# A change to a kernel

A Trainium2 kernel in Tile. Each change is traced through the code before it is run; then its result is given, and at the end why.

## The inputs

From the reference program:

~~~python
kernel_name = 'mk_xattn_ffn_d2_seqx_r8_12bbb5'
~~~

The reference program's inputs, by name, type and shape:

~~~text
x: float32 [4, 512, 128]
ctx_1024: float32 [4, 32, 128]
L0_xattn_ln_m_g: float32 [128]
L0_xattn_ln_m_b: float32 [128]
L0_xattn_ln_l_g: float32 [128]
L0_xattn_ln_l_b: float32 [128]
L0_xattn_Wq: float32 [128, 1024]
L0_xattn_Wkv: float32 [128, 2048]
L0_xattn_Wout: float32 [1024, 128]
L0_ffn_router_w: float32 [128, 8]
L0_ffn_router_b: float32 [8]
L0_ffn_w1: float32 [8, 128, 1024]
L0_ffn_w2: float32 [8, 512, 128]
L1_xattn_w_q: float32 [128, 128]
L1_xattn_w_kv: float32 [128, 16]
L1_xattn_w_concat: float32 [128, 128]
L1_ffn_Wr: float32 [128, 8]
L1_ffn_Wg: float32 [8, 128, 256]
L1_ffn_Wu: float32 [8, 128, 256]
L1_ffn_Wd: float32 [8, 256, 128]
~~~

## The kernel

This version passes the check below. Parts that the changes do not touch are left out, as marked.

~~~python
from contextlib import ExitStack
import numpy as np
import concourse.bass as bass
import concourse.tile as tile
from concourse import mybir
from concourse._compat import with_exitstack
F32 = mybir.dt.float32
F32R = mybir.dt.float32r
I32 = mybir.dt.int32
BF16 = mybir.dt.bfloat16
AF = mybir.ActivationFunctionType
ALU = mybir.AluOpType
AX = mybir.AxisListType
PSUM = bass.MemoryType.PSUM
DRAM = bass.MemoryType.DRAM
B, S, D = 4, 512, 128
H, DH = 16, 64
CK = 32
NT = S // 128
AHEAD = 6
# ... lines 21 to 41 stand in the diff
for _k, _w in (
    ("id", 128), ("one", 128),
    ("m16", 16), ("desc", 8), ("tri", 64), ("s128", 20), ("j", 128), ("tok", 24), ("slot", 40), ("sel", 128), ("u", 128), ("e0", 1), ("e64", 1),
):
    _C[_k] = slice(_n, _n + _w)
    _n += _w
C_N, C_A = _n, _C["sel"].start
def const_array():
# ... lines 50 to 52 left out
    c[:, _C["one"]] = 1.0
# ... lines 54 to 56 left out
    for h in range(4):
        c[64 + h, _C["sel"].start + h * CK : _C["sel"].start + (h + 1) * CK] = 1.0
# ... lines 59 to 66 left out
class Ordered:
    class Engine:
        def __init__(self, tc, eng):
            self.tc, self.eng, self.last = tc, eng, None
        def __getattr__(self, k):
            f = getattr(self.eng, k)
            def call(*a, **kw):
                r = f(*a, **kw)
                ins = getattr(r, "ins", None)
                if ins is not None:
                    if self.last is not None:
                        self.tc.add_manual_dep(
                            ins, self.last.name,
                            mybir.DependencyInfo(mybir.DependencyClass.NoSync, mybir.DependencyReason.DATA),
                            reason="kept in the order of calls",
                        )
                    self.last = ins
                return r
            return call
    def __init__(self, tc, nc, engines):
        self._nc = nc
        for e in engines:
            setattr(self, e, Ordered.Engine(tc, getattr(nc, e)))
    def __getattr__(self, k):
        return getattr(self._nc, k)
# ... lines 92 to 95 left out
):
    nc = tc.nc
    E = ctx.enter_context
    ET = mybir.EngineType
    pass
    one = E(tc.tile_pool(name="one", bufs=1))
    p2 = E(tc.tile_pool(name="p2", bufs=2))
    dr = E(tc.tile_pool(name="dr", bufs=1, space=DRAM))
    psS = E(tc.tile_pool(name="psS", bufs=3, space=PSUM))
    psC = E(tc.tile_pool(name="psC", bufs=2, space=PSUM))
    psV = E(tc.tile_pool(name="psV", bufs=1, space=PSUM))
    psM = E(tc.tile_pool(name="psM", bufs=2, space=PSUM))
    def bank(pool, tag):
        return pool.tile([128, 512], F32, name=f"ps{tag}", tag=tag)
    fill = [(psM, "m")]
    def fbank():
        return bank(*fill[0])
    now = [0]
    todo = {}
    def at(hs, f, *args):
        assert hs >= now[0]
        todo.setdefault(hs, []).append((lambda: f(*args)) if args else f)
    def later(k, f, *args):
        at(now[0] + k, f, *args)
    def tick():
        q = todo.get(now[0], [])
        while q:
            q.pop(0)()
        todo.pop(now[0], None)
        now[0] += 1
    def drain():
        while todo:
            tick()
# ... lines 129 to 149 left out
    def bc(ap, shape):
        return ap.to_broadcast(shape)
    def rsqrt(v, n):
        y = p2.tile([128, NT], F32, name="ln_rs", tag="ln_rs")[:, :n]
        t = p2.tile([128, NT], F32, name="ln_t", tag="ln_t")[:, :n]
        nc.vector.tensor_copy(t, v.bitcast(I32))
        nc.vector.tensor_scalar(y.bitcast(I32), t, -0.5, 1597463007.0, ALU.mult, ALU.add)
        for _ in range(3):
            nc.vector.scalar_tensor_tensor(t, y, -0.5, y, ALU.mult, ALU.mult)
            nc.vector.tensor_tensor(t, t, v, ALU.mult)
            nc.vector.scalar_tensor_tensor(y, t, 1.5, y, ALU.add, ALU.mult)
        return y
    def layer_norm(dst, src, n, twice=False):
        st = {}
        def stats():
            t = p2.tile([128, NT, 6], F32, name="ln_st", tag="ln_st")
            mv = p2.tile([128, NT, 2], F32, name="ln_mv", tag="ln_mv")
            for i in range(n):
                nc.vector.bn_stats(t[:, i, :], src[:, i, :])
            for i in range(n):
                nc.vector.bn_aggr(mv[:, i, :], t[:, i, :])
            ve = p2.tile([128, NT], F32, name="ln_ve", tag="ln_ve")
            if twice:
                nc.vector.tensor_scalar(ve[:, :n], mv[:, :n, 1], 1.0 + EPS, EPS * EPS, ALU.mult, ALU.add)
            else:
                nc.vector.tensor_scalar(ve[:, :n], mv[:, :n, 1], EPS, None, ALU.add)
            st["mv"], st["rs"] = mv, rsqrt(ve[:, :n], n)
        def apply():
            mv, rs = st["mv"], st["rs"]
            if "exp" not in mark and "coarse" in mark:
                nb = p2.tile([128, NT], F32, name="ln_nb", tag="ln_ve")
                nc.vector.scalar_tensor_tensor(nb[:, :n], mv[:, :n, 0], -1.0, rs, ALU.mult, ALU.mult)
                for i in range(n):
                    nc.scalar.activation(dst[:, i, :], src[:, i, :], AF.Identity, bias=nb[:, i : i + 1], scale=rs[:, i : i + 1])
                return
            for i in range(n):
                ins = nc.vector.tensor_scalar(
                    dst[:, i, :], src[:, i, :], mv[:, i, 0:1], rs[:, i : i + 1],
                    ALU.subtract, ALU.mult,
                )
# ... lines 190 to 195 stand in the diff
            nc.tensor.transpose(ps[:, i * 128 : (i + 1) * 128], z[:, i, :], ident)
        return ps
    xs = one.tile([128, B * NT, 128], F32, name="xs")
    cst = one.tile([128, C_A], F32, name="cst")
    def load_x(b):
        ld = nc.sync.dma_start(xs[:, b * NT : (b + 1) * NT, :], x[b].rearrange("(t p) d -> p t d", p=128))
        if b:
            held(ld, "third")
    cx = one.tile([128, NT, 128], F32, name="cx", tag="rec")[:, 0:1, :]
# ... lines 205 to 207 left out
    ident, ones = cst[:, _C["id"]], cst[:, _C["one"]]
    ones32 = ones[:, 0:32]
    gb = one.tile([128, 4], F32, name="gb")
    for i, p in enumerate((llg, llb, lmg, lmb)):
        (nc.sync if i < 2 else nc.gpsimd).dma_start(gb[:, i : i + 1], p.rearrange("(p o) -> p o", o=1))
    rws = one.tile([128, NE], F32, name="rws")
    rbs = one.tile([128, NE], F32, name="rbs")
    wrs = one.tile([128, NE], F32, name="wrs")
# ... lines 216 to 221 stand in the diff
    Wt = [(whi[:, i, :], wlo[:, i, :]) for i in range(3)]
    NS = 4
    big = one.tile([128, NS * 4096], F32R, name="big")
    stk = big.rearrange("p (s k i c) -> p s k i c", s=NS, k=4, i=2)
    RA, RB, LA, LB = ([stk[:, s, k] for s in range(NS)] for k in range(4))
    Ahi = one.tile([128, B, H, CK], F32R, name="Ahi")
    Alo = one.tile([128, B, H, CK], F32R, name="Alo")
    vcz = [one.tile([128, H, DH], F32, name=f"vcz{i}") for i in range(2)]
    vcd = dr.tile([B, CK, H, DH], F32, name="vcd")
    dens = [dr.tile([4, 512], F32, name=f"den{i}") for i in range(2)]
    with tc.tile_pool(name="raw", bufs=1) as raw:
# ... lines 233 to 239 left out
        def split_w(i, c, eng, key=None):
            ins = nc.scalar.copy(whi[:, i, c], wraw[:, i, c])
            if key:
                held(ins, key)
            sub_hi(eng, wlo[:, i, c], wraw[:, i, c], whi[:, i, c])
        lat, V, mcx = {}, {}, {}
        def prep_batch(b):
            z = one.tile([128, NT, 128], F32, name="lnz", tag="lnz")
            n1 = layer_norm(z, xs[:, b * NT : (b + 1) * NT, :], NT, True)
            st = {}
            def tr():
                st["ps"] = transposed(z)
            def ev():
                hi = p2.tile([128, 512], F32R, name="lathi", tag="lathi")
# ... lines 254 to 263 left out
        def proj_q(b, pr):
            s = (b * 8 + pr) % NS
            sl = slice(pr * 128, pr * 128 + 128)
            ra, rb_ = RA[s], RB[s]
# ... lines 268 to 315 left out
        def prep_ctx():
# ... lines 317 to 319 left out
            ch = raw.tile([128, 128], F32R, name="ch")
# ... lines 321 to 323 left out
            def tr():
# ... lines 325 to 377 left out
                def f():
                    ps = bank(psC, "c")
                    for i in range(n):
                        mm(ps[:, i * (z - a) * CK : (i + 1) * (z - a) * CK], lat[b][0][:, (t + i) * 128 : (t + i) * 128 + 128],
                           Ahi[:, b, a:z, :].rearrange("p h k -> p (h k)"))
                    nc.vector.tensor_reduce(
                        m[:, a:z, t : t + n].rearrange("p h t -> p t h"),
                        ps[:, 0 : n * (z - a) * CK].rearrange("p (t h k) -> p t h k", t=n, k=CK), AX.X, ALU.max, negate=True
                    )
# ... lines 387 to 394 left out
                def f():
                    ps = bank(psC, "c")
                    mm(ps, RA[s][:, i, t * 128 : t * 128 + 128], LA[s][:, i, :])
                    nc.vector.tensor_reduce(mc[:, i, t : t + 1], ps, AX.X, ALU.max, negate=True)
# ... lines 399 to 417 left out
        acc, osb, P4, half, psvs = {}, {}, {}, {}, {}
        def s_tile(b, pr, i, kt):
            s = (b * 8 + pr) % NS
            ps = bank(psS, "s")
            ks = slice(kt * 128, kt * 128 + 128)
# ... lines 423 to 425 left out
            P = pP.tile([128, 512], F32, name="P", tag="P")
            mark["exp"] = nc.scalar.activation(P, ps, AF.Exp, scale=DH ** -0.5)
            return P
        def ctx_tile(b, g):
# ... lines 430 to 435 left out
            P = p2.tile([128, 512], F32, name="P4", tag="P4")
# ... lines 437 to 443 left out
                a = pA.tile([128, 512], F32, name="acc", tag="acc")
# ... lines 445 to 451 left out
        def av(b, pr, kt, Ps):
# ... lines 453 to 456 left out
            for i in range(2):
                hh = (pr % 2) * 2 + i
                mm(psv[i * 64 : i * 64 + 64, :], v[:, kt, hh * 64 : hh * 64 + 64], Ps[i], kt == 0, False)
            for i in range(2):
                accum(b, pr * 2 + i, kt, Ps[i])
            if kt == 3:
                p4 = P4[(b, pr // 2)]
                mm(psv, vcz[b % 2][:, pr * 2 : pr * 2 + 2, :].rearrange("p h d -> p (h d)"), p4, False, True)
                o = pO.tile([128, 512], F32, name="osb", tag="osb")
                nc.scalar.copy(o, psv)
                osb[(b, pr)] = o
                for i in range(2):
                    h = pr * 2 + i
                    j = slice(CK * (h % 4), CK * (h % 4) + CK)
                    a = acc[(b, h)]
                    eng = nc.vector if b == B - 1 and h >= 14 else nc.gpsimd
                    eng.tensor_tensor(a[j, :], a[j, :], p4[j, :], ALU.add)
        def den(b, g, L=(3, 8, 9)):
            ps = fbank()
            for j in range(4):
                mm(ps[32 * j : 32 * j + 32, :], ones32, acc.pop((b, g * 4 + j)))
            r = one.tile([128, 512], F32, name="rec", tag="rec")
            nc.scalar.copy(r, ps)
            q = p2.tile([128, 16], F32, name="rq", tag="rq")
            for j in range(4):
                nc.sync.dma_start(
                    q[32 * j : 32 * j + 32, :], r[32 * j : 32 * j + 1, :].rearrange("o (c k) -> o c k", k=16)
                )
            R = [p2.tile([128, 512], F32, name="R", tag="R") for _ in range(2)]
            d = dens[g % 2]
            def rc():
                nc.vector.reciprocal(q, q)
                nc.sync.dma_start(d.rearrange("j (c k) -> (j c) k", k=16), q)
# ... lines 490 to 499 stand in the diff
            ps = fbank()
            for t in range(NT):
                for pp in range(2):
                    o = osb[(b, g * 2 + pp)]
                    mm(ps[:, t * 128 : t * 128 + 128], o[:, t * 128 : t * 128 + 128], wo[:, g * 2 + pp, :],
                       pp == 0, pp == 1)
            xt = xs[:, b * NT : (b + 1) * NT, :].rearrange("p t d -> p (t d)")
            later(1, lambda: nc.vector.tensor_tensor(xt, ps, xt, ALU.add))
# ... lines 508 to 523 left out
        drain()
        proj_q(0, 0)
        cfs[4]()
        sraw = one.tile([128, 512], F32, name="sraw", tag="rec")[:, 0 : C_N - C_A]
# ... lines 528 to 531 left out
        def stacks(k):
            cp = nc.scalar.copy if k else nc.vector.tensor_copy
            fs = (
# ... lines 535 to 542 left out
        fs = coarse(0, 0)
        for f in fs[:-2] + ctx_max(0, 0, 4) + fs[-2:]:
            f()
        drain()
# ... lines 547 to 563 left out
    pO = E(tc.tile_pool(name="pO", bufs=4))
    pP = E(tc.tile_pool(name="pP", bufs=10))
    pA = E(tc.tile_pool(name="pA", bufs=6))
    sm = E(tc.tile_pool(name="sm", bufs=1))
    bufs, scat = {}, {}
    bufs, scat = {}, {}
    class Route:
        def __init__(self, key, bs, w, bias, topk):
            self.key, self.bs, self.w, self.bias, self.topk = key, bs, w, bias, topk
            self.n = len(bs) * NT
            self.ntl = self.n * topk + NE - 1
            self.N = self.n * 128
            bufs[key] = (
                dr.tile([self.N, 128], F32, name=f"zd{key}"),
                dr.tile([topk * self.N + self.ntl * 128, 128], F32, name=f"yd{key}"),
# ... lines 579 to 592 stand in the diff
                ps = fbank()
                for t in range(NT):
                    mm(ps[:, t * NE : t * NE + NE], st["zT"][:, t * 128 : t * 128 + 128], self.w)
                i = self.bs.index(b) * NT
                dst = self.lg[:, i : i + NT, :]
                pl = ps[:, 0 : NT * NE].rearrange("p (t e) -> p t e", e=NE)
                if self.bias is None:
# ... lines 600 to 606 stand in the diff
            m = sm.tile([128, n, 1], F32, name="mx", tag="mx", bufs=2)
            nc.vector.tensor_reduce(m[:, :, 0], src, AX.X, ALU.max)
            q = sm.tile([128, n, NE], F32, name="q", tag="q", bufs=2)
            nc.vector.tensor_tensor(q, src, bc(m, [128, n, NE]), ALU.is_equal)
            nc.vector.tensor_tensor(q, q, desc, ALU.mult)
            k = sm.tile([128, n, 1], F32, name="k", tag="k", bufs=2)
            nc.vector.tensor_reduce(k[:, :, 0], q, AX.X, ALU.max)
            O = sm.tile([128, n, NE], F32, name="O", tag="O", bufs=2)
            nc.vector.tensor_tensor(O, q, bc(k, [128, n, NE]), ALU.is_equal)
            return m, O
        def choose(self):
            n, lg = self.n, self.lg
            m1, O1 = self.top(lg)
            self.Os = [O1]
            if self.topk == 1:
                ex = sm.tile([128, n, NE], F32, name="ex", tag="q", bufs=2)
                nc.vector.tensor_tensor(ex, lg, bc(m1, [128, n, NE]), ALU.subtract)
                nc.scalar.activation(ex, ex, AF.Exp)
                self.ex = ex
                self.Ot = sm.tile([128, n, NE], BF16, name="Ot", tag="Ot")
                nc.vector.tensor_copy(self.Ot, O1)
            else:
                l2 = sm.tile([128, n, NE], F32, name="l2", tag="l2")
                nc.vector.scalar_tensor_tensor(l2, O1, -3.0e38, lg, ALU.mult, ALU.add)
                m2, O2 = self.top(l2)
                self.Os.append(O2)
                d = sm.tile([128, n], F32, name="dl", tag="dl")
                nc.vector.tensor_tensor(d, m2[:, :, 0], m1[:, :, 0], ALU.subtract)
                nc.scalar.activation(d, d, AF.Exp)
                self.ex = d
                self.Ot = sm.tile([128, n, NE], BF16, name="Ot", tag="Ot")
                nc.vector.tensor_tensor(self.Ot, O1, O2, ALU.add)
        def counts(self):
# ... lines 640 to 642 left out
            N = n * NE
# ... lines 644 to 648 left out
        def weights(self):
# ... lines 650 to 664 left out
        def places(self):
            n, ntl, ps = self.n, self.ntl, self.ps
# ... lines 667 to 678 left out
            pr = ps[:, 0 : n * NE].rearrange("p (t e) -> p t e", e=NE)
            nc.vector.tensor_tensor(rk, pr, bc(base, [128, n, NE]), ALU.add)
            self.pos = []
            for O in self.Os:
                w = sm.tile([128, n, NE], F32, name="pw", tag="q", bufs=2)
                nc.vector.tensor_tensor(w, rk, O, ALU.mult)
                pf = sm.tile([128, n, 1], F32, name="pf", tag="pf", bufs=2)
                nc.vector.tensor_reduce(pf[:, :, 0], w, AX.X, ALU.add)
                hi = sm.tile([128, n, 1], F32, name="hi", tag="hi", bufs=2)
                nc.vector.tensor_scalar(hi, pf, 1.0 / 128, -0.498046875, ALU.mult, ALU.add)
                nc.vector.tensor_scalar(hi, hi, 12582912.0, -12582912.0, ALU.add, ALU.add)
                nc.vector.scalar_tensor_tensor(pf, hi, -128.0, pf, ALU.mult, ALU.add)
                self.pos.append((hi, pf))
            end = sm.tile([128, 1, NE], F32, name="end", tag="end")
            nc.vector.scalar_tensor_tensor(end, nt, 128.0, base, ALU.mult, ALU.add)
            te = pA.tile([128, 512], F32, name="te", tag="acc")[0:1, 0 : ntl * NE].rearrange("p (j e) -> p j e", e=NE)
            jj = cst[0:1, _C["slot"]][:, 0:ntl, None]
            nc.vector.tensor_tensor(te, bc(end[0:1], [1, ntl, NE]), bc(jj, [1, ntl, NE]), ALU.is_lt)
            tf = sm.tile([1, ntl], F32, name="tf", tag="tf")
            nc.vector.tensor_reduce(tf, te, AX.X, ALU.add)
            self.ti = one.tile([1, ntl], I32, name=f"ti{self.key}")
            nc.vector.tensor_scalar(self.ti, tf, float(NE - 1), None, ALU.min)
        def invert(self):
            n, ntl, N = self.n, self.ntl, self.N
            st = {}
            def chunk(k, c):
                hi, lo = self.pos[k]
                ts = slice(c * NT, c * NT + NT)
                if k + c == 0:
                    st["ps"] = fbank()
                T = sm.tile([128, NT, ntl], F32, name="T", tag="T", bufs=2)
                nc.vector.tensor_tensor(T, bc(hi[:, ts], [128, NT, ntl]), bc(cst[:, None, _C["j"]][:, :, 0:ntl], [128, NT, ntl]), ALU.is_equal)
                tok = cst[:, _C["tok"]][:, k * n + c * NT : k * n + c * NT + NT, None]
                nc.vector.tensor_tensor(T, T, bc(tok, [128, NT, ntl]), ALU.mult)
                Q = sm.tile([128, NT, 128], F32, name="Q", tag="Q")
                nc.vector.tensor_tensor(Q, bc(lo[:, ts], [128, NT, 128]), bc(cst[:, None, _C["j"]], [128, NT, 128]), ALU.is_equal)
                for t in range(NT):
                    mm(st["ps"][:, 0:ntl], Q[:, t, :], T[:, t, :], k + c + t == 0,
                       k == self.topk - 1 and c * NT + t == n - 1)
            def ids():
                v = sm.tile([128, ntl], F32, name="v", tag="iv")
                nc.vector.tensor_copy(v, st["ps"][:, 0:ntl])
                m = sm.tile([128, ntl], F32, name="m", tag="im")
                nc.vector.tensor_scalar(m, v, 0.0, None, ALU.is_equal)
                nc.vector.scalar_tensor_tensor(m, cst[:, _C["slot"]][:, 0:ntl], float(self.topk * N), m, ALU.add, ALU.mult)
                nc.vector.scalar_tensor_tensor(m, v, -1.0, m, ALU.add, ALU.add)
                self.dst = one.tile([128, ntl], I32, name=f"dst{self.key}")
                nc.vector.tensor_copy(self.dst, m)
                if self.topk == 2:
                    nc.vector.tensor_scalar(m, v, float(N), float(-N), ALU.is_gt, ALU.mult)
                    nc.vector.tensor_tensor(v, v, m, ALU.add)
                nc.vector.tensor_scalar(v, v, -1.0, 0.0, ALU.add, ALU.max)
# ... lines 731 to 741 stand in the diff
                skip_runtime_bounds_check_because="the expert number is clamped to 0..7 where it is computed",
# ... lines 743 to 749 stand in the diff
                    out=xt[j // LD][:, j % LD, :], out_offset=None, in_=zd,
                    in_offset=bass.IndirectOffsetOnAxis(ap=r.src[:, j : j + 1], axis=0),
                )
        def X(j):
            if j >= r.ntl:
                return
            ps = bank(psM, "m")
            nc.tensor.transpose(ps[:, 0:128], xt[j // LD][:, j % LD, :], ident)
            xx = p2.tile([128, 4, 128], F32R, name="xx", tag="P4")
            xh, xl = xx[:, 0], xx[:, 1]
            nc.scalar.copy(xh, ps[:, 0:128])
            sub_hi(nc.vector, xl, ps[:, 0:128], xh)
            xT[j] = (xh, xl)
        def Hs(j):
            if j >= r.ntl:
                return
            e, xx = es[j], xT.pop(j)
            h = [bank(psS, "s") for _ in range(nch // 2)]
            for c, ps in enumerate(h):
                mm3(ps, xx, (wh(e, c), wl(e, c)))
            a = h[0][:, 0:F]
            g = h[1] if nch == 4 else h[0][:, F : 2 * F]
# ... lines 772 to 778 stand in the diff
            else:
                nc.vector.scalar_tensor_tensor(th, th, 0.5, g, ALU.mult, ALU.mult)
            act[j] = th
        def T(j):
            if not 0 <= j < r.ntl:
                return
            th = act.pop(j)
            ps = bank(psM, "m")
            for c in range(nch):
                nc.tensor.transpose(ps[:, c * 128 : c * 128 + 128], th[:, c * 128 : c * 128 + 128], ident)
            aTs[j] = aT = pP.tile([128, 512], F32, name="aT", tag="P")[:, 0:F]
            nc.scalar.copy(aT, ps[:, 0:F])
        def Y(j):
            if not 0 <= j < r.ntl:
                return
            aT = aTs.pop(j)
            py = bank(psV, "v")
            for c in range(nch):
                mm(py[:, 0:128], aT[:, c * 128 : c * 128 + 128], wd(es[j], c), c == 0, c == nch - 1)
            y = pO.tile([128, 512], F32, name="y", tag="osb")[:, 0:128]
            nc.scalar.copy(y, py[:, 0:128])
            ins = nc.gpsimd.indirect_dma_start(
                out=yd, out_offset=bass.IndirectOffsetOnAxis(ap=r.dst[:, j : j + 1], axis=0), in_=y, in_offset=None,
            ).ins
# ... lines 803 to 821 stand in the diff
        def load():
            for k in range(r.topk):
                yg.append(pA.tile([128, NT, 128], F32, name="yg", tag="acc"))
                ld = nc.sync.dma_start(
                    yg[k], bufs[r.key][1][k * r.N + i * 128 : k * r.N + i * 128 + 512, :].rearrange("(t p) d -> p t d", p=128)
                ).ins
                for ins in scat[r.key]:
                    tc.add_manual_dep(
                        ld, ins.name,
# ... lines 831 to 841 stand in the diff
    VW = [vcz[b // 2][:, (b % 2) * 8 : (b % 2) * 8 + 8, :].rearrange("p a c -> p (a c)") for b in range(B)]
    m16 = bc(cst[:, _C["m16"]][:, :, None], [128, H, CK])
    def prep_l1():
        st = {}
        fs = []
        def a():
            t = one.tile([128, 8, 128], F32, name="l1in", tag="wo")
# ... lines 849 to 853 left out
        def b_():
            ps = fbank()
            nc.tensor.transpose(ps[:, 0:128], st["cx"], ident)
            nc.tensor.transpose(ps[:, 128:256], st["wq"], ident)
            st["cT"] = one.tile([128, 512], F32, name="cT1", tag="rec")
            nc.scalar.copy(st["cT"][:, 0:256], ps[:, 0:256])
            wt = st["cT"][:, 256:512].rearrange("p (i h c) -> p i h c", i=2, c=8)
            for i in range(2):
                nc.vector.tensor_copy(wt[:, i], bc(st["wk"][:, None, i * 8 : i * 8 + 8], [128, 16, 8]))
        def c():
            ps = fbank()
            for i in range(2):
                mm(ps[:, i * 128 : i * 128 + 128], st["cT"][:, 256 + i * 128 : 384 + i * 128], st["cT"][:, 0:128])
            kv = one.tile([128, 512], F32, name="kv1", tag="latf")[:, 0:256]
            nc.scalar.copy(kv, ps[:, 0:256])
            st["kv"] = kv.rearrange("p (a b k) -> p a b k", a=2, b=B)
        fs += [a, None, b_, None, c, None]
        def d(b, i):
            bd = pA.tile([128, H, CK], F32, name="bd", tag="acc")
            nc.vector.tensor_tensor(bd, bc(st["kv"][:, i, b, None, :], [128, H, CK]), m16, ALU.mult)
            st[("bd", i, b)] = bd
        def e(b):
            ps = fbank()
# ... lines 877 to 879 left out
        def f(b):
            ps = fbank()
            bd = st[("bd", 1, b)]
            for j in range(4):
                mm(ps[:, j * 128 : j * 128 + 128], bd[:, j * 4 : j * 4 + 4, :].rearrange("p h k -> p (h k)"), st["wc"])
            nc.scalar.copy(VW[b], ps)
        for b in range(B):
            fs += [lambda b=b: d(b, 0), lambda b=b: d(b, 1), lambda b=b: e(b), lambda b=b: f(b)]
# ... lines 888 to 908 stand in the diff
            q["m"] = sm.tile([128, H, 1], F32, name="mx1", tag="mx1", bufs=2)
            nc.vector.tensor_reduce(q["m"][:, :, 0], s3, AX.X, ALU.max)
            q["P"] = pA.tile([128, H, CK], F32, name="P1", tag="acc")
            nc.vector.tensor_tensor(q["P"], s3, bc(q["m"], [128, H, CK]), ALU.subtract)
            nc.scalar.activation(q["P"], q["P"], AF.Exp, scale=8.0 ** -0.5)
        def su():
            d = sm.tile([128, H, 1], F32, name="sm1", tag="sm1", bufs=2)
# ... lines 916 to 922 stand in the diff
            for j in range(4):
                nc.tensor.transpose(ps[:, j * 128 : j * 128 + 128], Pf[:, j * 128 : j * 128 + 128], ident)
            q["T"] = pA.tile([128, 512], F32, name="PT", tag="acc")
            nc.scalar.copy(q["T"], ps)
        def o():
            q["o"] = fbank()
            for j in range(4):
# ... lines 930 to 936 stand in the diff
    def split_to(hi, lo, raw_, eng):
        nc.scalar.copy(hi, raw_)
        sub_hi(eng, lo, raw_, hi)
    def stage(e):
# ... lines 941 to 952 left out
    def wd_load():
        nc.scalar.dma_start(
            we["t"][:, 4096:6144].rearrange("p (e c d) -> p e c d", e=NE, c=2), Wd.rearrange("e (c p) d -> p e c d", p=128)
        )
    def gu_load():
        v = [p2.tile([128, NT, 256], F32, name=f"gu{i}", tag="V").rearrange("p a c -> p (a c)") for i in range(2)]
        v.append(one.tile([128, 8, 128], F32, name="gu2", tag="wo").rearrange("p a c -> p (a c)"))
        r = [p2.tile([128, 512], F32, name=f"gu{i}", tag="R") for i in (3, 4)]
# ... lines 961 to 971 left out
    units = [(b, g) for b in range(B) for g in range(4)]
# ... lines 973 to 979 left out
    drain()
    r0 = [Route(f"0{i}", bs, rws, rbs, 1) for i, bs in enumerate(GROUPS)]
    def run_at(h, fs, step=1):
# ... lines 983 to 986 left out
    def at_list(h, ks, fs):
        for k, f in zip(ks, fs):
            at(h + k, f)
# ... lines 990 to 1031 left out
    for u in range(len(units)):
        slot(u)
        h0 = base + u * 16
        if u == 8:
            at_list(h0, (0, 5, 6, 8), r0[0].logits(0))
        if u == 11:
            at_list(h0, (0, 5, 6, 8), r0[0].logits(1))
        if u == 12:
            route_tail(r0[0], h0 + 2, 2)
        if u == 14:
            at_list(h0 + 8, (0, 5, 6, 8), r0[1].logits(2))
# ... lines 1043 to 1052 left out
        b, g = units[u]
        for n in range(8):
            pp, kt = divmod(n, 4)
            pr = g * 2 + pp
            if n == 3:
                ctx_tile(b, g)
            Ps = [s_tile(b, pr, i, kt) for i in range(2)]
            pend.append((b, pr, kt, Ps))
            tick()
            if len(pend) > 1:
                av(*pend.pop(0))
            tick()
    while pend:
# ... lines 1066 to 1131 stand in the diff
    "L0_ffn_w2", "L1_xattn_w_q", "L1_xattn_w_kv", "L1_xattn_w_concat", "L1_ffn_Wr", "L1_ffn_Wg",
    "L1_ffn_Wu", "L1_ffn_Wd",
]
def kernel(**inputs):
    import concourse.bacc as _bacc
# ... lines 1137 to 1139 left out
    for name in _INS:
        a = np.ascontiguousarray(inputs[name])
        arrays[f"in_{name}_dram"] = a
        args.append(nc.dram_tensor(f"in_{name}_dram", a.shape, mybir.dt.from_np(a.dtype), kind="ExternalInput").ap())
    c = const_array()
    arrays["in_const_dram"] = c
    args.append(nc.dram_tensor("in_const_dram", c.shape, F32, kind="ExternalInput").ap())
    args.append(nc.dram_tensor("out_0_dram", (B, S, D), F32, kind="ExternalOutput").ap())
# ... lines 1148 to 1151 left out
~~~

## The check

Each version is built for the chip and then run in the instruction-level simulator with its race detector on. The run must end, and the outputs must be finite and agree with the reference within bounds. A version can fail by a data race, a semaphore race, a deadlock, NaN or inf, wrong values, a read of memory that it has not written, or a refusal by the build. The simulator fills memory that was never written with NaN and refuses most reads of bytes that still belong to an earlier tile. Tile gives a tile its slot at its first write; tiles of one tag take their slots in the order in which the code first writes them, while other ready work may be reordered; a deadlock over slots is found when the kernel is built. The race detector takes semaphore waits and drains, with what follows from them, as order. Queue order serves between TensorE's matmuls and transposes, except in the row-tile case below; on another engine it does not order a compute instruction's write after an earlier compute instruction's read, whatever the distance. It also counts as data races, when nothing orders them, two engines on one PSUM bank and 32-partition quadrant, reads included; two matmuls from different row tiles of one tiling mode into one bank and quadrant; and two Pool instructions in which different Q7 cores both read or both write the same 16 partitions, the cores being counted from each operand's start partition. A wait on an engine's compute instruction covers its earlier compute instructions. Most reads of SBUF or PSUM bytes last written under another tensor's name are refused, padding included.

## Change 1, to the kernel above

~~~diff
--- before.py
+++ after.py
@@ -21,21 +21,11 @@
 NE = 8
 EPS = 1e-5
 GROUPS = ((0, 1), (2, 3))
-SCHED = dict(
-    ord=("vector", "tensor", "gpsimd", "scalar"),
-    out14=3, out15=10, wd=14, lg3=(12, 13, 14, 15), rB=(16, 17, 18, 19, 21, 22, 24),
-    l1=[12, 13, 14] + [16 + i for i in range(16)], gu=33, p0=False, p1=False,
-    f0A=[2 * i for i in range(17)],
-    sA=dict(
-        load=(0, 0), add=(4, 5), prep=((5, 6, 7), (9, 10, 12)),
-        tile=((8, 10, 12, 14), (16, 18, 20, 22)), lg=((22, 23, 24, 25), (30, 31, 32, 33)), route=(34, 35, 36, 37, 39, 40, 41, 42, 43)),
-    f0B=[0, 2, 4, 6, 9, 13, 17, 21, 25, 29, 31, 33, 35, 37, 39, 41, 43],
-    sB=dict(
-        load=(0, 0), add=(4, 5), prep=((5, 6, 7), (9, 10, 12)),
-        tile=((8, 10, 12, 14), (16, 18, 20, 22)), lg=((22, 23, 24, 25), (30, 31, 32, 33)), route=(34, 35, 36, 37, 39, 40, 41, 42, 43)),
-    f1A=[0, 1, 2, 3, 4, 5, 6, 9, 12, 15, 18, 21, 24, 27, 29, 31, 33, 34, 35, 36, 37, 39, 41, 43, 44],
-    finA=((3, 6), (8, 10)),
-    f1B=list(range(40)),
+PAT = (
+    [2] * 4 + [3] * 20,
+    [0, 0, 0, 4, 4, 4, 5, 6, 6, 6, 6, 6, 6, 6, 6, 6, 6],
+    [0, 0, 0, 0, 0, 4] + [4] * 30,
+    [0] * 8 + [1] * 20,
 )
 _C = {}
 _n = 0
@@ -190,6 +180,30 @@
                 if i == 0:
                     pin(ins)
         return stats, apply
+    def norm_by_tile(alloc, src):
+        t = p2.tile([128, NT, 6], F32, name="ln_st", tag="ln_st")
+        mv = p2.tile([128, NT, 2], F32, name="ln_mv", tag="ln_mv")
+        st = {}
+        def stat(i):
+            nc.vector.bn_stats(t[:, i, :], src[:, i, :])
+        def dev():
+            for i in range(NT):
+                nc.vector.bn_aggr(mv[:, i, :], t[:, i, :])
+            st["rs"] = p2.tile([128, NT], F32, name="ln_rs", tag="ln_rs")
+            ve = p2.tile([128, NT], F32, name="ln_ve", tag="ln_ve")
+            nc.vector.tensor_scalar(ve, mv[:, :, 1], EPS, None, ALU.add)
+            nc.gpsimd.tensor_tensor(st["rs"], ve, nhalf, ALU.pow)
+        def apply():
+            rs = st["rs"]
+            dst = alloc()
+            nb = p2.tile([128, NT], F32, name="ln_nb", tag="ln_t")
+            nc.vector.scalar_tensor_tensor(nb, mv[:, :, 0], -1.0, rs, ALU.mult, ALU.mult)
+            for i in range(NT):
+                if i % 2:
+                    nc.scalar.activation(dst[:, i, :], src[:, i, :], AF.Identity, bias=nb[:, i : i + 1], scale=rs[:, i : i + 1])
+                else:
+                    nc.vector.tensor_scalar(dst[:, i, :], src[:, i, :], mv[:, i, 0:1], rs[:, i : i + 1], ALU.subtract, ALU.mult)
+        return stat, dev, apply
     def transposed(z):
         ps = fbank()
         for i in range(NT):
@@ -216,6 +230,8 @@
     wo = one.tile([128, 8, 128], F32, name="wo", tag="wo")
     selm = one.tile([128, 128], F32R, name="selm")
     before, every = one.tile([128, 128], BF16, name="before"), one.tile([128, 128], BF16, name="every")
+    nhalf = one.tile([128, NT], F32, name="nhalf")
+    nc.gpsimd.memset(nhalf, -0.5)
     wp = one.tile([128, 6144], F32R, name="wp", tag="wp")
     whi = wp[:, 0:3072].rearrange("p (i c) -> p i c", i=3)
     wlo = wp[:, 3072:6144].rearrange("p (i c) -> p i c", i=3)
@@ -490,10 +506,13 @@
                 for pp in range(2):
                     for i in range(2):
                         nc.sync.dma_start(R[pp][i * 64 : i * 64 + 64, :], d[pp * 2 + i].partition_broadcast(64))
-            later(L[0], rc)
+            if L:
+                later(L[0], rc)
             def mul(pp):
                 o = osb[(b, g * 2 + pp)]
                 nc.vector.tensor_tensor(o, o, R[pp], ALU.mult)
+            if not L:
+                return [lambda: None, rc, lambda: mul(0), lambda: mul(1)]
             later(L[1], mul, 0)
             later(L[2], mul, 1)
         def outproj(b, g):
@@ -579,14 +598,21 @@
             )
             scat[key] = []
             self.lg = sm.tile([128, self.n, NE], F32, name=f"lg{key}", tag="lg", bufs=2)
-        def logits(self, b):
-            z = one.tile([128, NT, 128], F32, name="zr", tag="lnz")
-            s, a = layer_norm(z, xs[:, b * NT : (b + 1) * NT, :], NT)
+        def logits(self, b, late=False):
             st = {}
+            def z():
+                st["n"] = one.tile([128, NT, 128], F32, name="zr", tag="lnz")
+                return st["n"]
+            src = xs[:, b * NT : (b + 1) * NT, :]
+            s, a = None, None
+            if late:
+                stat, s, a = norm_by_tile(z, src)
+            else:
+                s, a = layer_norm(z(), src, NT)
             def tr():
                 i = self.bs.index(b) * 512
-                nc.sync.dma_start(bufs[self.key][0][i : i + 512, :].rearrange("(t p) d -> p t d", p=128), z)
-                ps = transposed(z)
+                nc.sync.dma_start(bufs[self.key][0][i : i + 512, :].rearrange("(t p) d -> p t d", p=128), st["n"])
+                ps = transposed(st["n"])
                 st["zT"] = pA.tile([128, 512], F32, name="zT", tag="acc")
                 nc.scalar.copy(st["zT"], ps)
             def lg():
@@ -600,7 +626,7 @@
                     nc.vector.tensor_copy(dst, pl)
                 else:
                     nc.vector.tensor_tensor(dst, pl, bc(self.bias[:, None, :], [128, NT, NE]), ALU.add)
-            return [s, a, tr, lg]
+            return ([stat] if late else []) + [s, a, tr, lg]
         def top(self, src):
             n = self.n
             desc = bc(cst[:, None, _C["desc"]], [128, n, NE])
@@ -731,11 +757,11 @@
                 self.src = one.tile([128, ntl], I32, name=f"src{self.key}")
                 nc.vector.tensor_copy(self.src, v)
             return [lambda k=k, c=c: chunk(k, c) for k in range(self.topk) for c in range(len(self.bs))] + [ids]
-    def ffn(r, wh, wl, wd, nch, pool=False):
+    def ffn(r, wh, wl, wd, nch, pool=lambda j: False, ahead=()):
         zd, yd = bufs[r.key]
         LD = 4
         F = nch * 128
-        es, xt, xT, act, aTs = [], {}, {}, {}, {}
+        es, xt, xT, act, aTs, done = [], {}, {}, {}, {}, set()
         def regs():
             _, v = nc.values_load_multi_w_load_instructions(
                 r.ti[0:1, :], engines=[mybir.EngineType.PE], min_val=0, max_val=NE - 1,
@@ -743,7 +769,8 @@
             )
             es.extend(v)
         def load(j):
-            if j < r.ntl:
+            if j < r.ntl and j not in done and hasattr(r, "src"):
+                done.add(j)
                 if j % LD == 0:
                     xt[j // LD] = pP.tile([128, LD, 128], F32, name="xt", tag="P")
                 nc.gpsimd.indirect_dma_start(
@@ -772,7 +799,7 @@
             th = pP.tile([128, 512], F32, name="th", tag="P")[:, 0:F]
             nc.scalar.activation(th, a, AF.Tanh, scale=0.5)
             nc.vector.scalar_tensor_tensor(th, th, 1.0, a, ALU.add, ALU.mult)
-            if pool:
+            if pool(j):
                 gs = pP.tile([128, 512], F32, name="gs", tag="P")[:, 0:F]
                 nc.scalar.activation(gs, g, AF.Copy, scale=0.5)
                 nc.gpsimd.tensor_tensor(th, th, gs, ALU.mult)
@@ -803,19 +830,21 @@
             tc.declare_no_dep(ins, group=r.key, reason="every slot has a row of its own")
             tc.add_to_no_dep_group(r.key, ins)
             scat[r.key].append(ins)
+        def begin():
+            for j in range(AHEAD):
+                load(j)
+            regs()
+            X(0)
+            X(1)
         def step(j):
-            if j == 0:
-                for i in range(AHEAD):
-                    load(i)
-                regs()
-                X(0)
-                X(1)
-            load(j + AHEAD)
-            Hs(j)
-            T(j - 1)
-            X(j + 2)
-            Y(j - 2)
-        return [lambda j=j: step(j) for j in range(r.ntl + 2)]
+            def h():
+                if j + AHEAD < r.ntl:
+                    load(j + AHEAD)
+                elif ahead and 0 <= j + AHEAD - r.ntl < AHEAD:
+                    ahead[0](j + AHEAD - r.ntl)
+                Hs(j)
+            return [h, lambda: T(j - 1), lambda: X(j + 2), lambda: Y(j - 2)]
+        return load, begin, [step(j) for j in range(r.ntl + 2)]
     def combine(r, b):
         i = r.bs.index(b) * NT
         yg = []
@@ -831,11 +860,10 @@
                         mybir.DependencyInfo(mybir.DependencyClass.Sync, mybir.DependencyReason.DATA),
                         reason="a token's rows may come from any of the scatters",
                     )
-        def add():
-            for t in range(NT):
-                xt = xs[:, b * NT + t, :]
-                for y, w in zip(yg, r.wts):
-                    nc.vector.scalar_tensor_tensor(xt, y[:, t, :], w[:, i + t : i + t + 1], xt, ALU.mult, ALU.add)
+        def add(t):
+            xt = xs[:, b * NT + t, :]
+            for y, w in zip(yg, r.wts):
+                nc.vector.scalar_tensor_tensor(xt, y[:, t, :], w[:, i + t : i + t + 1], xt, ALU.mult, ALU.add)
         return [load, add]
     Mh = Ahi.rearrange("p b h k -> p b (h k)")
     Ml = Alo.rearrange("p b h k -> p b (h k)")
@@ -888,21 +916,23 @@
         return fs
     def attn1_prep(b):
         st = {}
-        z = pA.tile([128, NT, 128], F32, name="z1", tag="acc")
-        s, a = layer_norm(z, xs[:, b * NT : (b + 1) * NT, :], NT)
+        def z():
+            st["n"] = pA.tile([128, NT, 128], F32, name="z1", tag="acc")
+            return st["n"]
+        stat, s, a = norm_by_tile(z, xs[:, b * NT : (b + 1) * NT, :])
         def tr():
-            st["ps"] = transposed(z)
+            st["ps"] = transposed(st["n"])
             zh = p2.tile([128, 512], F32R, name="zh", tag="lathi")
             nc.scalar.copy(zh, st["ps"])
             zl = p2.tile([128, 512], F32R, name="zl", tag="latlo")
             sub_hi(nc.vector, zl, st["ps"], zh)
             st["z"] = (zh, zl)
-        return st, [s, a, tr, None]
-    def attn1_tile(st, b, t):
+        return st, [stat, s, a, tr]
+    def attn1_tile(st, b, t, pool):
         ts = slice(t * 128, t * 128 + 128)
         q = {}
         def s():
-            q["s"] = fbank()
+            q["s"] = bank(psS, "s")
             mm3(q["s"], (st["z"][0][:, ts], st["z"][1][:, ts]), (Mh[:, b], Ml[:, b]))
         def mx():
             s3 = q["s"].rearrange("p (h k) -> p h k", k=CK)
@@ -916,7 +946,7 @@
             nc.vector.tensor_reduce(d[:, :, 0], q["P"], AX.X, ALU.add)
             rc = sm.tile([128, H, 1], F32, name="rc1", tag="rc1", bufs=2)
             nc.vector.reciprocal(rc, d)
-            nc.vector.tensor_tensor(q["P"], q["P"], bc(rc, [128, H, CK]), ALU.mult)
+            (nc.gpsimd if pool else nc.vector).tensor_tensor(q["P"], q["P"], bc(rc, [128, H, CK]), ALU.mult)
         def tr():
             ps = fbank()
             Pf = q["P"].rearrange("p h k -> p (h k)")
@@ -930,7 +960,7 @@
                 mm(q["o"][:, 0:128], q["T"][:, j * 128 : j * 128 + 128], VW[b][:, j * 128 : j * 128 + 128], j == 0, j == 3)
             xt = xs[:, b * NT + t, :]
             nc.vector.tensor_tensor(xt, q["o"][:, 0:128], xt, ALU.add)
-        return [(0, s), (1, mx), (3, su), (5, tr), (6, o)]
+        return [s, mx, su, tr, o]
     we = {}
     def space():
         we["t"] = one.tile([128, 6144], F32, name="we", tag="wp")
@@ -1066,66 +1096,122 @@
         av(*pend.pop(0))
     fill[0] = (psC, "c")
     mark.pop("exp")
-    def steps(h, fs, ks):
-        for f, k in zip(fs, ks):
-            at(h + k, f)
-        return h + ks[len(fs) - 1] + 1
-    def second(i, h, k):
+    nc = Ordered(tc, nc, ("tensor", "vector", "scalar", "gpsimd"))
+    def weave(steps, chain, pat):
+        chain = list(chain)
+        for j, fs in enumerate(steps):
+            n = pat[j] if j < len(pat) else 0
+            for i, f in enumerate(fs):
+                f()
+                for _ in range((i + 1) * n // len(fs) - i * n // len(fs)):
+                    if chain:
+                        g = chain.pop(0)
+                        if g:
+                            g()
+        for g in chain:
+            if g:
+                g()
+    def par(*fs):
+        return lambda: [f() for f in fs]
+    def second(i, pool):
         r = Route(f"1{i}", GROUPS[i], wrs, None, 2)
-        for n, b in enumerate(r.bs):
-            cm = combine(r0[i], b)
-            at(h + k["load"][n], cm[0])
-            at(h + k["add"][n], cm[1])
-            st, fs = attn1_prep(b)
-            at_list(h, k["prep"][n], fs)
+        cm = {b: combine(r0[i], b) for b in r.bs}
+        pr = {}
+        lg = {}
+        tiles = []
+        pre = {}
+        for b in r.bs:
+            st, (stat, dev, app, tr) = attn1_prep(b)
+            load, add = cm[b]
+            pre[b] = [lambda t=t, add=add, stat=stat: (add(t), stat(t)) for t in range(NT)] + [dev, app, tr]
             for t in range(NT):
-                for o, f in attn1_tile(st, b, t):
-                    at(h + k["tile"][n][t] + o, f)
-            at_list(h, k["lg"][n], r.logits(b))
-        at_list(h, k["route"], [r.choose, r.counts, r.weights, r.places] + r.invert())
-        return r
-    def finish(r, h, ks):
-        for b, (k0, k1) in zip(r.bs, ks):
-            cm = combine(r, b)
-            at(h + k0, cm[0])
-            at(h + k1, cm[1])
-            at(h + k1 + 1, lambda b=b: nc.sync.dma_start(
-                out[b].rearrange("(t p) d -> p t d", p=128), xs[:, b * NT : (b + 1) * NT, :]))
+                tiles.append((b, t, attn1_tile(st, b, t, pool)))
+        a, z = r.bs
+        out_ = [cm[b][0] for b in r.bs], pre[a]
+        ch = []
+        n = len(tiles)
+        pb = list(pre[z])
+        post = []
+        for k in range(n + 3):
+            if k < n:
+                s, mx = tiles[k][2][0:2]
+                ch.append(par(s, mx))
+            if 0 <= k - 1 < n:
+                ch.append(tiles[k - 1][2][2])
+            if 0 <= k - 2 < n:
+                ch.append(tiles[k - 2][2][3])
+            if 0 <= k - 3 < n:
+                b, t, q = tiles[k - 3]
+                if b not in lg:
+                    lg[b] = r.logits(b, True)
+                ch.append(lambda q=q, t=t, stat=lg[b][0]: (q[4](), stat(t)))
+                if t == NT - 1 and b == a:
+                    post = lg[b][1:]
+            for _ in range(2):
+                if pb:
+                    ch.append(pb.pop(0))
+            if post:
+                ch.append(post.pop(0))
+        ch += post + lg[z][1:]
+        rt = [r.choose, r.counts, r.weights, r.places] + r.invert()
+        return r, out_[0], out_[1], ch, rt
     W0 = (wcol(2048, 0), wcol(2048, 1024), wdn(512, 0), 4)
     W1 = (wcol(1024, 0), wcol(1024, 512), wdn(256, 4096), 2)
-    K = SCHED
-    h = now[0]
-    nc = Ordered(tc, nc, K["ord"])
-    den(*units[15])
+    def now_(f, *a):
+        f(*a)
+        drain()
     for e in range(4, 8):
         w1_split(e, nc.vector)
         if e % 2:
             w2_load(e - 1)
-    at(h + K["out14"], outproj, *units[14])
-    at(h + K["out15"], outproj, *units[15])
-    at(h + K["wd"], wd_load)
-    at_list(h, K["lg3"], r0[1].logits(3))
-    at_list(h, K["rB"], [r0[1].choose, r0[1].counts, r0[1].weights, r0[1].places] + r0[1].invert())
-    at_list(h, K["l1"], [f for f in prep_l1() if f])
-    at(h + K["gu"], gu_load)
-    h1 = steps(h, ffn(r0[0], *W0, pool=K["p0"]), K["f0A"])
-    while now[0] < h1:
-        tick()
-    ra = second(0, h1, K["sA"])
-    h2 = steps(h1, ffn(r0[1], *W0, pool=K["p1"]), K["f0B"])
-    while now[0] < h2:
-        tick()
+    wd_load()
+    ld_b, begin_b, st_b = None, None, None
+    fB = {}
+    load, begin, st = ffn(r0[0], *W0, ahead=(lambda j: fB["f"][0](j),))
+    dn = den(*units[15], L=None)
+    chain = [dn[0], None, None, dn[1], None, None, None, dn[2], dn[3], lambda: now_(outproj, *units[14]), lambda: now_(outproj, *units[15])]
+    lg = r0[1].logits(3, True)
+    chain += [lambda: [lg[0](t) for t in range(NT)]] + lg[1:]
+    chain += [r0[1].choose, r0[1].counts, r0[1].weights, r0[1].places] + r0[1].invert()
+    fB["f"] = ffn(r0[1], *W0, pool=lambda j: True)
+    l1 = [f for f in prep_l1() if f]
+    chain += l1 + [gu_load]
+    begin()
+    weave(st, chain, PAT[0])
+    load, begin, st = fB["f"]
+    ra, lds, pre, ch, rt = second(0, True)
+    for f in lds:
+        f()
+    begin()
+    weave(st, pre + ch + rt, PAT[1])
     for e in range(NE):
         gu_split(e)
-    rb_ = second(1, h2, K["sB"])
-    h3 = steps(h2, ffn(ra, *W1), K["f1A"])
-    while now[0] < h3:
-        tick()
-    finish(ra, h3, K["finA"])
-    steps(h3, ffn(rb_, *W1), K["f1B"])
-    drain()
-    finish(rb_, now[0], ((0, 1), (0, 1)))
-    drain()
+    rb_, lds, pre, ch, rt = second(1, True)
+    for f in lds:
+        f()
+    fb = ffn(ra, *W1)
+    fb[1]()
+    weave(fb[2], pre + ch + rt, PAT[2])
+    fc = ffn(rb_, *W1)
+    fc[1]()
+    fin = []
+    for b in ra.bs:
+        cm = combine(ra, b)
+        fin.append((cm, b))
+    for cm, b in fin:
+        cm[0]()
+    def store(b):
+        nc.sync.dma_start(out[b].rearrange("(t p) d -> p t d", p=128), xs[:, b * NT : (b + 1) * NT, :])
+    ch = []
+    for cm, b in fin:
+        ch += [lambda cm=cm, t=t: cm[1](t) for t in range(NT)] + [lambda b=b: store(b)]
+    weave(fc[2], ch, PAT[3])
+    for b in rb_.bs:
+        cm = combine(rb_, b)
+        cm[0]()
+        for t in range(NT):
+            cm[1](t)
+        store(b)
 _INS = [
     "x", "ctx_1024", "L0_xattn_ln_m_g", "L0_xattn_ln_m_b", "L0_xattn_ln_l_g", "L0_xattn_ln_l_b",
     "L0_xattn_Wq", "L0_xattn_Wkv", "L0_xattn_Wout", "L0_ffn_router_w", "L0_ffn_router_b", "L0_ffn_w1",
~~~

### Trace

1. The diff, hunk by hunk.
- `SCHED` is replaced by `PAT`, the number of chain items per FFN step.
- New `norm_by_tile`: allocates `t` (tag `ln_st`) and `mv` (tag `ln_mv`) when called, and adds a GpSimd `ALU.pow`. `nb` goes under tag `ln_t`. All are in `p2`, bufs=2.
- New `nhalf` [128, 4], set by a GpSimd memset.
- `den` with `L=None` returns closures. Its first part runs at the call.
- `logits(late=True)` uses `norm_by_tile` and allocates `zr` (tag `lnz`, bufs=1) late.
- `ffn` is split into `load`, `begin` and steps, and can prefetch the next route's `xt` (tag `P`, bufs=10).
- `combine.add` now works per tile.
- `attn1_prep` uses `norm_by_tile`. `attn1_tile` takes its score bank from `psS` (tag `s`, bufs=3), and its multiply may go to GpSimd.
- The tail is rewritten with `weave` and `second`, under `Ordered` on four engines.

2. Operands. `nc.gpsimd.tensor_tensor(st["rs"], ve, nhalf, ALU.pow)` has three SBUF fp32 [128, 4] operands starting at partition 0. `nhalf` is written by the memset at setup and `ve` by the line above. The Trainium skill does not say whether GpSimd accepts `pow`, so a build refusal stays possible here.
The GpSimd multiply on `q["P"]` (pool `pA`) and `rc` (pool `sm`) is SBUF only. With `pool=lambda j: True`, ScalarE copies `g` out of PSUM into `gs` before GpSimd reads it. This respects the Trainium skill's "PSUM — Partial Sum Buffer", which bars GpSimd from PSUM.

3. Sizes. For `r0`, n = 8 and ntl = 8 + 7 = 15, giving 17 steps; `PAT[1]` has 17 entries. Its sum is 12 + 5 + 60 = 77.
`pre` has 7 items. `ch` has 8 × 4 + 7 + 4 + 4 = 47, and `rt` has 4 + 4 + 1 = 9. The total of 63 fits.
With n = 4 one item follows each of h, T, X and Y. With n = 6 the counts are 1, 2, 1, 2.

4. Prefetch. In the first weave the chain is 11 + 5 + 7 = 23 items up to `ids` of `r0[1]`. Steps 0 to 3 take 8 items and steps 4 to 8 take 15, so `ids` is traced at the end of step 8. `ahead[0](0)` first runs at j = 9, since 9 + 6 − 15 = 0. `r.src` exists by then, and `done` stops `begin` from loading again.

5. Do `ln_mv` or `ln_st` need three slots? The order in `ch` for `second`:
- k=0: s0, add/stat z0, z1
- k=1: s1, su0, z2, z3
- k=2: s2, su1, tr0, dev z, app z
- k=3: s3, su2, tr1, o0+stat, tr z

`ln_st` of a is released at dev a in `pre`, that of z at k=2, and that of `lg[a]` is first written at k=3. Each `mv` is released at its apply. `lg[z]` is first written at k=7, in the same round in which `lg[a]` has already run dev at k=6. Two slots suffice. `zr` of a is read by tr at k=8, before apply of z writes the next `lnz` tile at the end of `ch`.

6. Does tag `acc` (6 slots) overflow in `second`? `lds` writes `yg` for both batches first: 2 tiles when topk of `r0[i]` is 1. `yg` of a is freed after `pre` item 4, and `z1` of a comes next and is freed at its tr.
At k=2: P0, P1 and P2 are live, PT0 is written and frees P0, and then `z1` of z is written. The peak is P1, P2, PT0, z1, then P3 at k=3, giving 5. PT1 makes 6, but `tr()` has its transposes read P1 before the copy writes PT1. In steady state the live set is P(k), P(k−1), PT(k−2) and PT(k−3), plus `zT` for one round. That stays within six.

7. Does tag `s` (3 banks) deadlock? `Hs` with nch = 4 takes two banks and traces all their readers inside the same call. `par(s, mx)` takes one bank, and its last read, the subtract into `q["P"]`, is in the same item. Each allocation therefore waits only on instructions traced earlier, and `Ordered` keeps queue order equal to trace order, so no cycle forms. Tag `c` behaves the same way for `tr`, `o` and `lg`, where writer and reader are in one closure.

8. Tag `c` (2 banks) across items. `invert` holds `st["ps"]` from chunk (0,0) to `ids`. `counts` appears to set `self.ps`, which `places` reads; lines 640 to 648 are left out. `rt` runs choose, counts, weights, places and chunks in sequence, and the FFN steps in between use only `m`, `s` and `v`, so at most two `c` banks are live.
`den` runs at its call, before `begin()`, and its bank is copied into `r` at once. `now_(outproj, …)` drains the `later(1, …)` add straight away.

9. Tag `osb` (4 slots). Units 14 and 15 hold four `osb` tiles until `outproj`. These are chain items 10 and 11. Steps 0 to 3 take 2 items each, so items 9, 10 and 11 fall in step 4, with n = 3 giving counts 0, 1, 1, 1 after h, T, X and Y.
`Y(j - 2)` first does work at step 2, as Y(0): `y = pO.tile(..., tag="osb")`, written by `nc.scalar.copy(y, py…)`. This is traced before either `outproj`.

10. Following that through, on the condition that neither `outproj` for unit 14 nor for unit 15 has run earlier; the diff calls both after the loop, as the old code did at h+3 and h+10. `av` writes one `osb` tile per `pr`, two per unit, so four are live, and `pO` has bufs=4.
Y(0)'s copy waits for a slot, which is freed only when the `outproj` matmuls of unit 14 have read their tiles. Those matmuls are traced in step 4, after X(6). On the ordered TensorE queue they follow Y(1) in step 3. Y(1) writes `bank(psV, "v")`, and `psV` has bufs=1, so it needs Y(0)'s `py` released, and that release needs the stalled copy.
The cycle is: copy of Y(0) → `osb` slot → `outproj` 14 matmuls → Y(1) matmuls → `v` bank → copy of Y(0).

11. Does the old schedule conflict with this count? There `f0A` placed step 2 at h+4, after `out14=3`. Two slots were freed by instructions traced before Y(0), so the constant agrees with four held tiles.
In the new order Y(0) comes before `outproj` 14, and both Y(0) and Y(1) are traced under `Ordered`. That holds even if the left-out helper `mm` were to bypass the wrapper, because `nc` is rebound in the enclosing scope that the closures read.

12. Later places. In the last weave `fin` loads 2 × 2 `yg` tiles under `acc`, and the FFN steps use no `acc`. The final loop takes two more per batch after those are released. `store` follows its adds through Tile's tracking of `xs`.

13. Weighing. The `osb`/`v` cycle of step 10 follows on every schedule, and a deadlock over slots is found when the kernel is built. A refusal of GpSimd `pow` could come earlier, at tracing, but it is only possible. The forecast is a deadlock.

Verdict before the run: it deadlocks (chance of passing: 7 in 100).

### Result

The version deadlocked.

~~~text
DeadlockException: Deadlock detected!
Tile l1in_5884 (needed by I-5885, InstDMACopy from kernel.py::878) is waiting for a slot of tag 'wo' of pool 'one' (bufs=1); all of that tag's slots are held by wo_89.
Tile y_5485 (needed by I-5486, InstTensorCopy from kernel.py::64) is waiting for a slot of tag 'osb' of pool 'pO' (bufs=4); all of that tag's slots are held by osb_5017, osb_5138, osb_5242, osb_5307.
Tile R_5334 (needed by I-5448, InstDMACopy from kernel.py::508) is waiting for a slot of tag 'R' (without tag= or offset=, a tile's tag is its name) of pool 'p2' (bufs=2); all of that tag's slots are held by R_5235, R_5236.
Tile psv_5517 (needed by I-5518, InstMatmult from kernel.py::64) is waiting for a slot of tag 'v' of pool 'psV' (bufs=1); all of that tag's slots are held by psv_5480.
If the tiles on a line above must be live at the same time, raise bufs= for their tag or give some of them another tag.
  line 1234, in kernel: with tile.TileContext(nc) as tc:
~~~

## Trying a fix

Step 10 has the `osb`/`v` cycle: `y_5485` waits for the four `osb` tiles, and `psv_5517` for `psv_5480`. The `R` line is a second fault. `R_5334` belongs to unit 15; `R_5235` and `R_5236` are numbered between `osb_5138` and `osb_5242`, so unit 14's `den` ran inside the last unit. Its `mul` calls, 8 and 9 ticks later, are likely still in `todo`. The new tail no longer ticks there: `dn[1]` writes unit 15's `R` first, and only `now_` drains, after unit 14's `outproj`. `l1in_5884` follows: `wo_89` is held for `outproj`. A repair must run the pending calls before `den` of unit 15, and unit 14's `outproj` before Y(0). Chain item 0, a no-op, can carry it without moving later items; raising `bufs` would leave the late `mul`.

~~~diff
--- before.py
+++ after.py
@@ -1169,6 +1169,7 @@
     fB = {}
     load, begin, st = ffn(r0[0], *W0, ahead=(lambda j: fB["f"][0](j),))
+    drain()
     dn = den(*units[15], L=None)
-    chain = [dn[0], None, None, dn[1], None, None, None, dn[2], dn[3], lambda: now_(outproj, *units[14]), lambda: now_(outproj, *units[15])]
+    chain = [lambda: now_(outproj, *units[14]), None, None, dn[1], None, None, None, dn[2], dn[3], None, lambda: now_(outproj, *units[15])]
     lg = r0[1].logits(3, True)
     chain += [lambda: [lg[0](t) for t in range(NT)]] + lg[1:]
~~~

Draining traces unit 14's two `mul` calls, so both `R` slots come free before `dn[1]`. Its `outproj` then runs in step 0, leaving two `osb` slots for Y(0) and Y(1); unit 15's follows in step 4. The chain keeps 23 items up to `ids`, so the prefetch count stands. Bank `c` is read within each drained call. The remaining risk is a fault this deadlock hid: `pow` on GpSimd in the run, a race in the rewritten tail, or left-out lines. Chance of passing: 66 in 100.

The patched version passed the check.

The pass confirms the two moves together: both cycles are gone and the outputs agree with the reference, in the simulator and not on a chip. Neither line was run alone. The patch cures the fault by moving places in the queues and raises no `bufs`. Its two placements are enough, but the try's "must" is too strict: the drain had to come before unit 14's `outproj` and unit 15's multiplies, not before `den`, and in the cycle of step 10 that `outproj` had only to stand ahead of Y(1) on TensorE, not of Y(0). It gives up only the place of unit 14's `outproj` in step 4 and leaves the weave otherwise whole. That its multiplies were still in `todo` rests partly on left-out lines. No other printed place needs mending.

## Why change 1 failed

The rule comes from the message: tiles of a tag that must be live together cannot exceed its `bufs`, so under `Ordered` the last reader of a held tile must not stand in its engine's queue behind an instruction that waits for the write that needs its slot. Tracing the reader before that write is enough. The earlier kernel met this by its constants: `out14=3` came before `f0A` step 2 at 4.

The second fault has a rule of its own: a deferred call takes its place in the queue when it is traced, not when it is registered. With the ticks gone, `later(L[1], mul, 0)` and `later(L[2], mul, 1)` of unit 14 likely waited for the first `now_` drain, behind unit 15's multiplies on the ordered VectorE queue. Those need the slots that unit 14's multiplies free. `now_` also calls `f(*a)` before `drain()`, so `outproj` of unit 14 would have been traced ahead of its own scaling. Before the change the ticks ran the queued calls, and unit 15's `rc` came only at `L[0]`, three ticks on.

On a chip. The build stops while the instructions are being ordered, so no program exists and nothing reaches a chip.

The trace in hindsight. One sentence of step 11 is false: had `mm` bypassed the wrapper, the TensorE order would not have been forced and the cycle would not follow. It does not bypass it, since the message places the stalled matmul at `kernel.py::64`, the line `r = f(*a, **kw)` of `Ordered`. Steps 9 and 10 decided it: the four holders in the message settle step 10's condition that neither `outproj` had run.

The trace missed the `R` line. Step 8 noted that `now_` drains the `later(1, …)` add but did not ask what else was still in `todo` once the ticks were removed.

Step 2's doubt on GpSimd `ALU.pow` is settled for the build and simulator, since the patched version keeps that line and passed. Step 8 rested on the left-out body of `counts` for `self.ps`.

To carry over. When a tail is rescheduled under forced per-engine order, list for each shared tag the tiles still held from the previous phase and check that none of their last readers is queued behind an instruction that waits for the first write that needs its tile's slot; tracing the readers before that write is enough. When the tick loop of a deferred-work queue is removed, check what is still queued and where it now gets traced.
